# A change to a kernel

A Trainium2 kernel in raw Bass. Each change is traced through the code before it is run; then its result is given, and at the end why.

## The inputs

From the reference program:

~~~python
kernel_name = 'mk_gnn_preln_d1_gnn_r8_954763'
_drawn_inputs = setup_inputs
def setup_inputs(seed: int=0):
    np.random.seed(seed)
    _w = jnp.asarray
    def _rec_inputs():
        import jax
        import jax.numpy as jnp
        _gk = jax.random.key(seed)
        x = -0.000202 + 1 * jax.random.normal(jax.random.fold_in(_gk, 1), (12500, 128), jnp.float32)
        src = jax.random.randint(jax.random.fold_in(_gk, 2), (400000,), 0, 12500, jnp.int32)
        dst = jax.random.randint(jax.random.fold_in(_gk, 3), (400000,), 0, 12500, jnp.int32)
        _o = jnp.argsort(dst, stable=True)
        src = src[_o]
        dst = dst[_o]
        return (x, src, dst)
    x, src, dst = _rec_inputs()
    def _L0_gnn_setup():
        import jax, jax.numpy as jnp
        import numpy as np
        N_NODES = 6250
        N_EDGES = 100000
        DIM = 128
        BN_EPS = 1e-05
        key = jax.random.key(seed)
        ks = jax.random.split(key, 12)
        d = DIM
        s = 1.0 / np.sqrt(d)
        x = jax.random.normal(ks[0], (N_NODES, d), dtype=jnp.float32)
        edge_index = jax.random.randint(ks[1], (2, N_EDGES), 0, N_NODES, dtype=jnp.int64)
        W_msg = jax.random.uniform(ks[2], (d, d), jnp.float32, -s, s)
        b_msg = jax.random.uniform(ks[3], (d,), jnp.float32, -s, s)
        sa = 1.0 / np.sqrt(2 * d)
        W_att = jax.random.uniform(ks[4], (2 * d, 1), jnp.float32, -sa, sa)
        b_att = jax.random.uniform(ks[5], (1,), jnp.float32, -sa, sa)
        W_ih = jax.random.uniform(ks[6], (3 * d, d), jnp.float32, -s, s)
        b_ih = jax.random.uniform(ks[7], (3 * d,), jnp.float32, -s, s)
        W_hh = jax.random.uniform(ks[8], (3 * d, d), jnp.float32, -s, s)
        b_hh = jax.random.uniform(ks[9], (3 * d,), jnp.float32, -s, s)
        gamma = jnp.ones((d,), jnp.float32)
        beta = jnp.zeros((d,), jnp.float32)
        return {'x': x, 'edge_index': edge_index, 'W_msg': W_msg, 'b_msg': b_msg, 'W_att': W_att, 'b_att': b_att, 'W_ih': W_ih, 'b_ih': b_ih, 'W_hh': W_hh, 'b_hh': b_hh, 'gamma': gamma, 'beta': beta}
    _L0_gnn_all = _L0_gnn_setup()
    _L0_gnn_in = {k: v for k, v in _L0_gnn_all.items() if k in ('W_msg', 'b_msg', 'W_att', 'b_att', 'W_ih', 'b_ih', 'W_hh', 'b_hh', 'gamma', 'beta')}
    del _L0_gnn_all
    return {'x': x, 'src': src, 'dst': dst, 'L0_gnn_W_msg': _L0_gnn_in['W_msg'], 'L0_gnn_b_msg': _L0_gnn_in['b_msg'], 'L0_gnn_W_att': _L0_gnn_in['W_att'], 'L0_gnn_b_att': _L0_gnn_in['b_att'], 'L0_gnn_W_ih': _L0_gnn_in['W_ih'], 'L0_gnn_b_ih': _L0_gnn_in['b_ih'], 'L0_gnn_W_hh': _L0_gnn_in['W_hh'], 'L0_gnn_b_hh': _L0_gnn_in['b_hh'], 'L0_gnn_gamma': _L0_gnn_in['gamma'], 'L0_gnn_beta': _L0_gnn_in['beta']}
def setup_inputs(seed=0):
    import zlib
    import numpy as np
    out = dict(_drawn_inputs(seed))
    spreads = {'L0_gnn_gamma': (1.0, 0.2), 'L0_gnn_beta': (0.0, 0.1)}
    factors = {'L0_gnn_b_ih': 4.688, 'L0_gnn_b_hh': 4.889}
    for name, (base, spread) in spreads.items():
        noise = np.random.default_rng([zlib.crc32(name.encode()), seed]).standard_normal(out[name].shape)
        drawn = base * np.exp(spread * noise) if base else spread * noise
        out[name] = jnp.asarray(drawn.astype(out[name].dtype))
    for name, factor in factors.items():
        out[name] = (out[name] * factor).astype(out[name].dtype)
    return out
~~~

## The kernel

This version passes the check below. Parts that the changes do not touch are left out, as marked.

~~~python
from contextlib import ExitStack
import concourse.bass as bass
from concourse import mybir
F32 = mybir.dt.float32
BF16 = mybir.dt.bfloat16
I32 = mybir.dt.int32
U32 = mybir.dt.uint32
ALU = mybir.AluOpType
ACT = mybir.ActivationFunctionType
AX_X = mybir.AxisListType.X
ENGINE = mybir.EngineType
P = 128
CHUNK = 512
TPC = CHUNK // P
EPS = 1e-5
BLOCKS = 52
UNITS = BLOCKS + 1
STEPS_U = 40
SET = 40
GROUP = 10
GROUPS_S = SET // GROUP
SPARSE = 1480
SETS = SPARSE // SET
GROUPS = SPARSE // GROUP
LAST_TILES = 10
WIN = 64
PAIR = 2
PAIRS_B = P // PAIR
BATCH = 8
BEATS = PAIRS_B // BATCH
PER_BEAT = STEPS_U // BEATS
PARTS = 36
PARTS_AT = 3
DENSE_AT = 7
SET_LAG = 2
GRU_AT = (2, 10, 18, 26, 33)
RZ_AT = (8, 16, 23, 32, 39)
U_AT = (10, 18, 25, 34, 40)
N_AT = (13, 21, 28, 37, 43)
NEW_AT = (15, 23, 30, 39, 45)
NEW_BACK_AT = 22
ROWS_RING = 10
GATES_RING = 8
GATES_EARLY = 8
ZEROED = 384
STEP = 128
BOUNDED = "node ids: 0 to the number of nodes by their definition, then held at the first dense node"
def first_tile(u):
    return (SPARSE - LAST_TILES) * u // BLOCKS if u <= BLOCKS else SPARSE
def tiles_before(u, s):
    n = first_tile(u + 1) - first_tile(u)
    return first_tile(u) + (min(s, n) if u == BLOCKS else s * n // STEPS_U)
def tile_at(u, s):
    t = tiles_before(u, s)
    return t if tiles_before(u, s + 1) > t else None
def groups_before(u, s):
    if u == BLOCKS and s > LAST_TILES + SET_LAG:
        return GROUPS
    return GROUPS_S * (max(0, tiles_before(u, s) - SET_LAG) // SET)
def scattered_at(t):
    k, i = t // SET, t % SET
    if k == 0 or i > 3:
        return (t,)
    return ((), (), (t - 2, t - 1), (t - 1, t))[i]
def groups_needed(j):
    return min(GROUPS, 16 * (j // 5) + (6, 9, 12, 15, 18)[j % 5])
def gru_jobs(steps):
    jobs, at, gathered = [], {}, 0
    for u in range(UNITS):
        for slot, s in enumerate(GRU_AT):
            if slot in ((4,) if u == BLOCKS else (1, 3)):
                continue
            ready = sum(1 for j in range(gathered, steps) if groups_needed(j) <= groups_before(u, s))
            if slot == 0 and u >= 2:
                job = ("dense", u - 2)
            elif slot and ready >= (2 if slot == 2 and u < BLOCKS else 1):
                job = ("gather", gathered)
                gathered += 1
            else:
                continue
            at[u, slot] = len(jobs)
            jobs.append(job)
    jobs.append(("dense", BLOCKS - 1))
    jobs += [("gather", j) for j in range(gathered, steps)]
    return jobs, at
def dense_at(u, s):
    return (u + 1, s - DENSE_AT) if s >= DENSE_AT else (u, s + STEPS_U - DENSE_AT)
def slices_of(part, total):
    return range(part * total // PARTS, (part + 1) * total // PARTS)
def up(n, m):
    return -(-n // m) * m
def tiles_of(width):
    return [(j, min(P, width - j * P)) for j in range(-(-width // P))]
def wait_reuse(engine, semaphore, times):
    if not (isinstance(times, int) and times <= 0):
        engine.wait_ge(semaphore, times)
def gnn_program(nc, x, src, dst, W_msg, b_msg, W_att, b_att, W_ih, b_ih, W_hh, b_hh, gamma, beta, out):
    NODES, D = x.shape
    EDGES = src.shape[0]
    assert D == P and EDGES % P == 0
    TILES = EDGES // P
    ROW = D + 1
    WIDE = D + 2
    HI = -(-NODES // P)
    CHUNKS = -(-NODES // CHUNK)
    LAST = NODES - (CHUNKS - 1) * CHUNK
    D0 = NODES - BLOCKS * P
    GEDGES = GROUP * P
    GROWS = GROUPS // 2
    STEPS = -(-D0 // STEP)
    LAST_STEP = D0 - (STEPS - 1) * STEP
    KEYS = 2 * HI
    QCOLS = -(-BLOCKS * PAIRS_B // P)
    QHALF = -(-QCOLS // 2)
    HALVES = (range(0, QHALF), range(QHALF, QCOLS))
    TURNS = -(-QHALF // 4)
    TURNED = 12 + 2 * TURNS
    ALL_TURNED = TURNED + 2 * TURNS
    QTILES = QCOLS * P
    COARSE = next(r for r in range(P, 0, -1) if TILES % r == 0)
    FINE = TILES // COARSE
    JOBS, JOB_AT = gru_jobs(STEPS)
    B_FIRST = up(D0 + P, CHUNK) // P
# ... lines 124 to 128 left out
    table = nc.dram_tensor("node_table", (NODES, ROW), F32, kind="Internal").ap()
    hT_dram = nc.dram_tensor("hT_spill", (P, NODES), F32, kind="Internal").ap()
    b_dram = nc.dram_tensor("dst_scores", (HI * P,), F32, kind="Internal").ap()
    idx_dram = nc.dram_tensor("sparse_src", (P, SPARSE), U32, kind="Internal").ap()
    rel_dram = nc.dram_tensor("sparse_dst", (P, SPARSE), F32, kind="Internal").ap()
    lo_dram = nc.dram_tensor("dense_lo", (P, QTILES), BF16, kind="Internal").ap()
    key_dram = nc.dram_tensor("dense_key", (P, 2 * QTILES), BF16, kind="Internal").ap()
    hn_dram = nc.dram_tensor("dense_new", (P, BLOCKS * P), F32, kind="Internal").ap()
    slow_agg = nc.dram_tensor("slow_agg", (NODES, D), F32, kind="Internal").ap()
    b_row = b_dram.rearrange("(o n) -> o n", o=1)
    b_col = b_dram.rearrange("(n o) -> n o", o=1)
    def width_of(c):
        return LAST if c == CHUNKS - 1 else CHUNK
    with ExitStack() as ctx:
        def sb(name, shape, dt=F32):
            return ctx.enter_context(nc.sbuf_tensor(name, shape, dt))
        def sem(name):
            return ctx.enter_context(nc.semaphore(name))
        def sems(name, n):
            return [sem(f"{name}{i}") for i in range(n)]
        AGG_W = up(D0 + WIN, 4)
        A_W = HI * P
        A1_AT, A0_AT = AGG_W, AGG_W + A_W
        M_AT = A0_AT + A_W
        big = sb("big", [P, M_AT + HI * WIDE])
        def part(at, width, rows=P):
            return big[0:rows, at:at + width]
        agg = part(0, AGG_W)
        LN_AT, KEY_AT = (A0_AT, A1_AT) if BLOCKS % 2 else (A1_AT, A0_AT)
# ... lines 158 to 160 left out
        def place(width, rows=P):
            spot[0] += width
            return part(spot[0] - width, width, rows)
# ... lines 164 to 203 left out
        X_AT = up(NODES, P)
        x_again = part(X_AT, HI * P).rearrange("p (t d) -> p t d", d=P)
        X_EARLY = (A0_AT - X_AT) // CHUNK
        X_DMAS = CHUNKS - 1 + len(tiles_of(LAST))
# ... lines 208 to 223 left out
        s_h = place(P)
        ones_end = place(P)
        ident_end = place(P)
        small = sb("small", [P, 12])
        eps, b_rz, gamma_c, beta_c = small[:, 0:1], small[:, 1:3], small[:, 3:4], small[:, 4:5]
        bad_row, bn_mv, bn = small[:, 5:6], small[:, 6:8], small[:, 8:12]
        ones = sb("ones", [P, P])[:, :]
        ident = sb("ident", [P, P])[:, :]
        lane = sb("lane", [P, WIN])
        lane_lo = sb("lane_lo", [P, P, 2], BF16)
        lane_key = sb("lane_key", [P, KEYS], BF16)
        gates = sb("gates", [P, 6, P])
        b_gates = sb("b_gates", [P, 6])
        group_at = sb("group_at", [1, GROUPS], I32)
        bad = sb("bad", [P, 6])
        bad_all = sb("bad_all", [1, 1], I32)
        set_idx = sb("set_idx", [P, 2, SET], U32)
        set_rel = sb("set_rel", [P, 2, SET])
        set_lo = sb("set_lo", [P, 2, PAIRS_B], BF16)
        set_key = sb("set_key", [P, 2, 2 * PAIRS_B], BF16)
        set_score = sb("set_score", [P, 2, P])
        set_win = sb("set_win", [P, 2, GROUPS_S, WIN])
        row_ring = sb("row_ring", [P, ROWS_RING, ROW])
        gate_ring = sb("gate_ring", [P, GATES_RING, WIN])
        lo_hot = sb("lo_hot", [P, 2, BATCH // 2, P, 2], BF16)
        key_hot = sb("key_hot", [P, 2, BATCH, HI, 2], BF16)
        h_blk = sb("h_blk", [P, 2, P])
        n_blk = sb("n_blk", [P, P])
        z_blk = sb("z_blk", [P, P])
        agg_blk = sb("agg_blk", [P, P])
        bn_all = sb("bn_all", [P, BLOCKS + STEPS, 6])
        ps = ctx.enter_context(nc.psum_tensor("ps", [P, 8, 512], F32))
        AM_BANK, SP_BANK, LANE_BANK, GRU_BANK = 4, 5, 6, 7
        def ps_rows(b, j):
            return ps[:, 2 + 2 * b + j // 2, (j % 2) * 256:(j % 2) * 256 + WIDE]
        def ps_pairs(q, j):
            return ps[:, 2 * (q % 2) + j // 2, (j % 2) * 256:(j % 2) * 256 + KEYS].rearrange("p (h w) -> p h w", w=2)
        def ps_quad(q):
            return ps[:, 2 * (q % 2):2 * (q % 2) + 2, :].rearrange("p b (t k) -> p (b t) k", t=2)[:, :, 0:KEYS].rearrange(
                "p t (h w) -> p h t w", w=2)
        def ps_window(g):
            return ps[:, SP_BANK, (g % GROUPS_S) * WIN:(g % GROUPS_S + 1) * WIN]
        ps_lane_lo = ps[:, LANE_BANK, 0:P]
        ps_lane_key = ps[:, LANE_BANK, P:P + HI]
        def turn_bank(e):
            return 6 + e % 2 if e < 11 else e % 2 if e < TURNED else (AM_BANK, GRU_BANK)[e % 2]
        def gru_sums(w):
            return [ps[:, GRU_BANK, g * P:g * P + w] for g in range(4)]
        table_consts = sem("table_consts")
        gru_consts = sem("gru_consts")
        ones_made = sem("ones_made")
        consts_made = sem("consts_made")
# ... lines 276 to 310 left out
        bad_summed = sem("bad_summed")
        bad_known = sem("bad_known")
        bases_made = sem("bases_made")
        b_rz_made = sem("b_rz_made")
        agg_zeroed = sem("agg_zeroed")
        set_loaded = sems("set_loaded", 2)
        keys_loaded = sems("keys_loaded", 2)
        score_loaded = sems("score_loaded", 2)
        lanes_kept = sem("lanes_kept")
        gathered = sems("gathered", ROWS_RING)
        gates_ready = sem("gates_ready")
        masks_ready = sem("masks_ready")
        tiles_summed = sem("tiles_summed")
        groups_added = sem("groups_added")
        hots_ready = sem("hots_ready")
        pairs_built = sem("pairs_built")
        pairs_kept = sem("pairs_kept")
        gates_dense = sem("gates_dense")
        block_parts = sem("block_parts")
# ... lines 330 to 372 left out
        def if_slow(eng, engine):
            eng.wait_ge(bad_known, 1)
            _, (total,) = nc.values_load_multi_w_load_instructions(
                bad_all[0:1, 0:1], engines=[engine], min_val=0, max_val=EDGES,
                skip_runtime_bounds_check_because="a count of windows: 0 to their number")
            register = eng.alloc_register(f"slow_{engine.name}")
            eng.reg_mov(register, total)
            return eng.If_ne(register, 0)
        def group_bases(first, n, engine):
            _, values = nc.values_load_multi_w_load_instructions(
                group_at[0:1, bass.ds(first, n)], engines=[engine], min_val=0, max_val=D0,
                skip_runtime_bounds_check_because=BOUNDED)
            return list(values)
        def set_ready(engine, k):
            engine.wait_ge(set_loaded[k % 2], 16 * (2 + GROUPS_S) * (k // 2 + 1))
        def keys_ready(engine, b):
            engine.wait_ge(keys_loaded[b % 2], 32 * (b // 2 + 1))
        def nodes_of(k):
            kind, i = JOBS[k]
            return (D0 + i * P, P) if kind == "dense" else (i * STEP, min(STEP, D0 - i * STEP))
        def entry_of(k):
            kind, i = JOBS[k]
            return i if kind == "dense" else BLOCKS + i
        def new_at(k):
            kind, i = JOBS[k]
            at, w = nodes_of(k)
            return h_blk[:, k % 2, :] if kind == "dense" and i < BLOCKS - 2 else part(at, w)
        def job_at(u, s, steps):
            for slot, step in enumerate(steps):
                v = u - (step // STEPS_U)
                if s == step % STEPS_U and (v, slot) in JOB_AT:
                    return JOB_AT[v, slot]
            return None
        def all_slow_tiles(eng, slow_tile):
            slow_tile(0, 0)
            slow_tile(0, 1)
            with eng.Fori(1, TILES // 2) as q:
                slow_tile(q, 0)
                slow_tile(q, 1)
            slow_tile(TILES // 2, 0)
        block = ctx.enter_context(nc.Block())
        @block.sync
        def _(sp):
            def load_x(c):
                wait_reuse(sp, z_done, c - 3)
                if width_of(c) == CHUNK:
                    sp.dma_start(xbuf[:, c % 4, :, :], x[c * CHUNK:(c + 1) * CHUNK, :].rearrange("(t p) d -> p t d", p=P)
                                 ).then_inc(x_loaded[c % 4], 16)
                else:
                    for j, n in tiles_of(LAST):
                        sp.dma_start(xbuf[0:n, c % 4, j, :], x[c * CHUNK + j * P:c * CHUNK + j * P + n, :]
                                     ).then_inc(x_loaded[c % 4], 16)
            def store_h(c):
                sp.wait_ge(h_done, c + 1)
                sp.dma_start(hT_dram[:, c * CHUNK:c * CHUNK + width_of(c)], hbuf[:, c % 2, 0:width_of(c)]
                             ).then_inc(h_stored[c % 2], 16)
            def store_rows(c):
                sp.wait_ge(rows_done, c + 1)
                if width_of(c) == CHUNK:
                    sp.dma_start(table[c * CHUNK:(c + 1) * CHUNK, :].rearrange("(t p) d -> p t d", p=P),
                                 m_all[:, c * TPC:(c + 1) * TPC, 0:ROW]).then_inc(table_stored, 16)
                else:
                    for j, n in tiles_of(LAST):
                        sp.dma_start(table[c * CHUNK + j * P:c * CHUNK + j * P + n, :],
                                     m_all[0:n, c * TPC + j, 0:ROW]).then_inc(table_stored, 16)
            def store_scores(half):
                rows = (slice(0, B_FIRST), slice(B_FIRST, HI))[half]
                sp.wait_ge(edges_kept, 11 + half)
                sp.dma_start(b_dram.rearrange("(h p) -> h p", p=P)[rows, :], b_turned[half]
                             ).then_inc(scores_stored[half], 16)
            def store_dense(half):
                q = HALVES[half]
                sp.wait_ge(edges_kept, (TURNED, ALL_TURNED)[half])
                sp.dma_start(lo_dram[:, q[0] * P:(q[-1] + 1) * P], lo_out[half].bitcast(BF16)[:, 0:len(q) * P]
                             ).then_inc(dense_stored[half], 16)
                sp.dma_start(key_dram[:, 2 * q[0] * P:2 * (q[-1] + 1) * P], key_out[half].bitcast(BF16)[:, 0:2 * len(q) * P]
                             ).then_inc(dense_stored[half], 16)
            def load_set(k):
                sp.dma_start(set_idx[:, k % 2, :], idx_dram[:, k * SET:(k + 1) * SET]).then_inc(set_loaded[k % 2], 16)
                sp.dma_start(set_rel[:, k % 2, :], rel_dram[:, k * SET:(k + 1) * SET]).then_inc(set_loaded[k % 2], 16)
                for g, base in enumerate(group_bases(k * GROUPS_S, GROUPS_S, ENGINE.SP)):
                    sp.dma_start(set_win[:, k % 2, g, :], b_row[:, bass.ds(base, WIN)].broadcast_to((P, WIN))
                                 ).then_inc(set_loaded[k % 2], 16)
            def load_keys(b):
                sp.dma_start(set_lo[:, b % 2, :], lo_dram[:, b * PAIRS_B:(b + 1) * PAIRS_B]).then_inc(keys_loaded[b % 2], 16)
                sp.dma_start(set_key[:, b % 2, :], key_dram[:, 2 * b * PAIRS_B:2 * (b + 1) * PAIRS_B]
                             ).then_inc(keys_loaded[b % 2], 16)
            def load_score(b):
                sp.dma_start(set_score[:, b % 2, :], b_row[:, D0 + b * P:D0 + (b + 1) * P].broadcast_to((P, P))
                             ).then_inc(score_loaded[b % 2], 16)
            def load_h(k):
                at, w = nodes_of(k)
                sp.dma_start(h_blk[:, k % 2, 0:w], hT_dram[:, at:at + w]).then_inc(h_loaded[k % 2], 16)
            def after_new(k):
                kind, b = JOBS[k]
                sp.wait_ge(new_done, k + 1)
                if kind == "dense" and b < BLOCKS - 2:
                    sp.dma_start(hn_dram[:, b * P:(b + 1) * P], h_blk[:, k % 2, :]).then_inc(new_stored, 16)
                    sp.wait_ge(new_stored, 16 * (b + 1))
                if k + 2 < len(JOBS):
                    load_h(k + 2)
# ... lines 474 to 516 left out
            def x_rows(c):
                return x[c * CHUNK:(c + 1) * CHUNK, :].rearrange("(p t) d -> p t d", t=TPC)
            def load_x_again(c):
                if width_of(c) == CHUNK:
                    sp.dma_start(x_again[:, c * TPC:(c + 1) * TPC, :], x_rows(c)).then_inc(x_back, 16)
                else:
                    for j, n in tiles_of(LAST):
                        sp.dma_start(x_again[0:n, c * TPC + j, :], x[c * CHUNK + j * P:c * CHUNK + j * P + n, :]
                                     ).then_inc(x_back, 16)
            def free_part(b, end):
                h = -(-(end - (LN_AT, KEY_AT)[b % 2]) // P)
                return next(i for i in range(PARTS) if slices_of(i, HI).stop >= h)
            def x_parts(b, s):
                chunks = range(X_EARLY) if b == BLOCKS - 2 else range(X_EARLY, CHUNKS)
                return [c for c in chunks if free_part(b, X_AT + (c + 1) * CHUNK) + PARTS_AT == s]
            for u in range(UNITS):
# ... lines 533 to 538 left out
                for s in range(STEPS_U):
                    t = tile_at(u, s)
                    if t is not None and t % SET == 0 and t and t // SET + 1 < SETS:
                        sp.wait_ge(tiles_summed, t)
                        load_set(t // SET + 1)
                    k = job_at(u, s, NEW_AT)
                    if k is not None:
                        after_new(k)
                    if u == BLOCKS - 1 and s == NEW_BACK_AT:
                        sp.wait_ge(block_parts, PARTS * (BLOCKS - 2) + free_part(BLOCKS - 2, D0 + (BLOCKS - 2) * P) + 1)
                        sp.dma_start(part(D0 + P, (BLOCKS - 3) * P), hn_dram[:, P:(BLOCKS - 2) * P]).then_inc(new_back, 16)
                    for c in x_parts(u - 1, s) if u >= BLOCKS - 1 else ():
                        sp.wait_ge(block_parts, PARTS * (u - 1) + s - PARTS_AT + 1)
                        load_x_again(c)
                    if u == BLOCKS and s == LAST_TILES + SET_LAG + 1:
                        sp.wait_ge(groups_added, GROUPS)
                        sp.dma_start(part(D0, P), hn_dram[:, 0:P]).then_inc(new_back, 16)
            with if_slow(sp, ENGINE.SP):
                sp.wait_ge(new_back, 32)
                sp.wait_ge(new_done, len(JOBS))
                sp.wait_ge(slow_zeroed, 1)
                for t in range(HI):
                    n = min(P, NODES - t * P)
                    sp.dma_start(slow_agg[t * P:t * P + n, :], s_zero[0:n, :]).then_inc(slow_cleared, 16)
                sp.wait_ge(slow_cleared, 16 * HI)
                def slow_tile(q, par):
                    t = 2 * q + par
                    wait_reuse(sp, slow_scattered[1 - par], (q + par) * 16)
                    sp.sem_inc(waits_passed, 1)
                    sp.dma_start(s_edge_i[:, 0:1], src[bass.ds(t * P, P)].rearrange("(e o) -> e o", o=1)
                                 ).then_inc(slow_src[par], 16)
                    sp.dma_start(s_edge_i[:, 1:2], dst[bass.ds(t * P, P)].rearrange("(e o) -> e o", o=1)
                                 ).then_inc(slow_dst[par], 16)
                    sp.dma_start(s_dstrow_i, dst[bass.ds(t * P, P)].rearrange("(o e) -> o e", o=1).broadcast_to((P, P))
                                 ).then_inc(slow_dsts[par], 16)
# ... lines 574 to 576 left out
                def slow_step(k, at, w, dense):
                    wait_reuse(sp, slow_new, k)
                    sp.sem_inc(waits_passed, 1)
                    if dense is not None:
                        wait_reuse(sp, slow_stored, dense * 16)
                        sp.sem_inc(waits_passed, 1)
                    sp.dma_start(s_nodes[0:w, :], slow_agg[bass.ds(at, w), :]).then_inc(slow_nodes, 16)
                    sp.dma_start(s_h[:, 0:w], hT_dram[:, bass.ds(at, w)]).then_inc(slow_nodes, 16)
                    if dense is not None:
                        sp.wait_ge(slow_new, k + 1)
                        sp.sem_inc(waits_passed, 1)
                        sp.dma_start(hn_dram[:, bass.ds(dense * P, P)], s_h).then_inc(slow_stored, 16)
# ... lines 589 to 607 left out
            sp.wait_ge(o_stored, 16 * (CHUNKS - 1 + len(tiles_of(LAST))))
        @block.gpsimd
        def _(pool):
            nc.gpsimd.memset(ones, 1.0).then_inc(ones_made, 1)
            nc.gpsimd.memset(eps[:, :], EPS).then_inc(consts_made, 1)
            nc.gpsimd.memset(b_table[:, D:ROW], 0.0).then_inc(consts_made, 1)
            nc.gpsimd.memset(bad[:, :], 0.0).then_inc(consts_made, 1)
            nc.gpsimd.iota(q_at, [[PAIR * P, QCOLS]], base=D0, channel_multiplier=PAIR,
                           allow_small_or_imprecise_dtypes=True).then_inc(consts_made, 1)
            nc.gpsimd.iota(lane[:, :], [[1, WIN]], base=0, channel_multiplier=0,
                           allow_small_or_imprecise_dtypes=True).then_inc(consts_made, 1)
            nc.gpsimd.iota(lane_lo[:, :, :], [[1, P], [0, 2]], base=0, channel_multiplier=0,
                           allow_small_or_imprecise_dtypes=True).then_inc(consts_made, 1)
            nc.gpsimd.iota(lane_key[:, :], [[1, KEYS]], base=0, channel_multiplier=0,
                           allow_small_or_imprecise_dtypes=True).then_inc(consts_made, 1)
            nc.gpsimd.memset(m_all[:, HI - 1, :], 0.0).then_inc(consts_made, 1)
            nc.gpsimd.memset(agg[:, 0:ZEROED], 0.0).then_inc(consts_made, 1)
            pool.wait_ge(ones_made, 1)
            nc.gpsimd.affine_select(out=ident, in_=ones, compare_op=ALU.is_equal, fill=0.0, base=0,
                                    pattern=[[1, P]], channel_multiplier=-1).then_inc(consts_made, 1)
            nc.gpsimd.memset(row_next, float(NODES)).then_inc(q_line_made, 1)
            nc.gpsimd.iota(starts[:, FINE:FINE + 1], [[0, 1]], base=0, channel_multiplier=FINE,
                           allow_small_or_imprecise_dtypes=True).then_inc(q_line_made, 1)
            nc.gpsimd.iota(q_line, [[PAIR, QCOLS * P]], base=D0, channel_multiplier=0,
                           allow_small_or_imprecise_dtypes=True).then_inc(q_line_made, 1)
            def found(c):
                return bass.IndirectOffsetOnAxis(ap=q_idx.bitcast(U32)[:, c:c + 1], axis=0)
            def half_of(buffers, half, width):
                n = len(HALVES[half])
                return buffers[half].bitcast(I32)[:, 0:n * width].rearrange("p (c e) -> p c e", e=width)
            by_tile = dst.rearrange("(t e) -> t e", e=P)
            for half in range(2):
                rows = half_of(wins, half, P)
                pool.wait_ge(tiles_found, half + 1)
                for i, c in enumerate(HALVES[half]):
                    nc.gpsimd.indirect_dma_start(rows[:, i, :], None, by_tile, found(c)).then_inc(tile_gathered[half], 16)
            for half in range(2):
                pool.wait_ge(tile_gathered[half], 16 * len(HALVES[half]))
# ... lines 646 to 651 left out
            for t in range(SPARSE):
                if t % SET == 0:
                    set_ready(pool, t // SET)
                wait_reuse(pool, tiles_summed, t + 1 - ROWS_RING)
                nc.gpsimd.indirect_dma_start(
                    row_ring[:, t % ROWS_RING, :], None, table,
                    bass.IndirectOffsetOnAxis(ap=set_idx[:, t // SET % 2, t % SET:t % SET + 1], axis=0)
                ).then_inc(gathered[t % ROWS_RING], 16)
            pool.wait_ge(block_parts, PARTS * BLOCKS)
            nc.gpsimd.memset(ones_end, 1.0).then_inc(ident_made, 1)
            pool.wait_ge(ident_made, 1)
            nc.gpsimd.affine_select(out=ident_end, in_=ones_end, compare_op=ALU.is_equal, fill=0.0, base=0,
                                    pattern=[[1, P]], channel_multiplier=-1).then_inc(ident_made, 1)
            with if_slow(pool, ENGINE.Pool):
                pool.wait_ge(slow_cleared, 16 * HI)
                def slow_tile(q, par):
                    def edge(i):
                        return bass.IndirectOffsetOnAxis(ap=s_idx[:, i:i + 1], axis=0)
                    pool.wait_ge(slow_idx, 2 * q + (par + 1))
                    pool.sem_inc(waits_passed, 1)
                    nc.gpsimd.indirect_dma_start(s_row, None, table, edge(0)).then_inc(slow_rows[par], 16)
                    nc.gpsimd.indirect_dma_start(s_score, None, b_col, edge(1)).then_inc(slow_scores[par], 16)
                    nc.gpsimd.indirect_dma_start(s_agg, None, slow_agg, edge(1)).then_inc(slow_aggs[par], 16)
                    pool.wait_ge(slow_made, 2 * q + (par + 1))
                    pool.sem_inc(waits_passed, 1)
                    nc.gpsimd.indirect_dma_start(slow_agg, edge(1), s_new, None).then_inc(slow_scattered[par], 16)
                all_slow_tiles(pool, slow_tile)
        @block.scalar
        def _(act):
# ... lines 681 to 704 left out
            def cast_lo(half):
                act.wait_ge(lo_made, half + 1)
                cols = slice(0, len(HALVES[half]) * P)
                nc.scalar.copy(near[half][:, cols], near[half].bitcast(I32)[:, cols]).then_inc(lo_cast, 1)
# ... lines 709 to 760 left out
            def gate(t):
                wait_reuse(act, tiles_summed, t + 1 - GATES_RING)
                if t % SET == 0:
                    set_ready(act, t // SET)
                act.wait_ge(gathered[t % ROWS_RING], 16 * (t // ROWS_RING + 1))
                nc.scalar.activation(gate_ring[:, t % GATES_RING, :], set_win[:, t // SET % 2, t % SET // GROUP, :], ACT.Sigmoid,
                                     bias=row_ring[:, t % ROWS_RING, D:ROW]).then_inc(gates_ready, 1)
            def dense_gate(b, h):
                return nc.scalar.activation(a_buf[b % 2][:, h, :], set_score[:, b % 2, :], ACT.Sigmoid, bias=m_all[:, h, D:ROW])
            def gru_rz(k, w):
                act.wait_ge(gru_summed, k + 1)
                wait_reuse(act, new_done, k)
                nc.scalar.activation(n_blk[:, 0:w], gru_sums(w)[0], ACT.Sigmoid, bias=b_rz[:, 0:1])
                nc.scalar.activation(z_blk[:, 0:w], gru_sums(w)[1], ACT.Sigmoid, bias=b_rz[:, 1:2]).then_inc(rz_done, 1)
            def gru_n(k, w):
                act.wait_ge(u_done, k + 1)
                nc.scalar.activation(n_blk[:, 0:w], n_blk[:, 0:w], ACT.Tanh, bias=b_gates[:, 2:3]).then_inc(n_done, 1)
# ... lines 778 to 820 left out
                def slow_tile(q, par):
                    act.wait_ge(slow_rows[par], q * 16 + 16)
                    act.wait_ge(slow_scores[par], q * 16 + 16)
                    nc.scalar.activation(s_att, s_row[:, D:ROW], ACT.Sigmoid, bias=s_score).then_inc(slow_att, 1)
                all_slow_tiles(act, slow_tile)
                def slow_step(k, w):
                    act.wait_ge(slow_sums, k + 1)
                    nc.scalar.activation(n_blk[:, 0:w], gru_sums(w)[0], ACT.Sigmoid, bias=b_rz[:, 0:1])
                    nc.scalar.activation(z_blk[:, 0:w], gru_sums(w)[1], ACT.Sigmoid, bias=b_rz[:, 1:2]
                                         ).then_inc(slow_rz, 1)
                    act.wait_ge(slow_u, k + 1)
                    nc.scalar.activation(n_blk[:, 0:w], n_blk[:, 0:w], ACT.Tanh, bias=b_gates[:, 2:3]).then_inc(slow_n, 1)
# ... lines 833 to 848 left out
        def _(dve):
            made = [0]
            def link(ins):
                made[0] += 1
                ins.then_inc(line, 1)
                dve.wait_ge(line, made[0])
            def at(row, width):
                return row.unsqueeze(2).broadcast_to((P, row.shape[1], width))
            def cols_of(half):
                return slice(HALVES[half][0], HALVES[half][-1] + 1)
            def grid(buffer, half, width):
                n = len(HALVES[half])
                return buffer[:, 0:n * width].rearrange("p (c e) -> p c e", e=width)
            def find_starts():
                dve.wait_ge(starts_loaded, 64)
                dve.wait_ge(q_line_made, 3)
                nc.vector.tensor_copy(starts[:, 0:FINE], dst_tiles.rearrange("r (f e) -> r f e", e=P)[:, :, 0])
                link(nc.vector.tensor_copy(row_first, dst_tiles[:, 0:1]))
                nc.vector.memset(row_first[0:1, :], -1.0)
                link(nc.vector.tensor_copy(row_next[0:COARSE - 1, :], next_i[0:COARSE - 1, :]))
            def count_below(half, rows, width):
                cols, below = cols_of(half), grid(cmps, half, width)
                link(nc.vector.tensor_tensor(below, grid(rows.bitcast(I32), half, width), at(q_at[:, cols], width), ALU.is_lt))
                link(nc.vector.tensor_reduce(q_cnt[:, cols], below, AX_X, ALU.add))
                return cols
# ... lines 874 to 887 left out
            def find_firsts(half):
                dve.wait_ge(tile_gathered[half], 16 * len(HALVES[half]))
                cols = count_below(half, wins[half], P)
                link(nc.vector.scalar_tensor_tensor(out=q_first[:, cols], in0=q_tile[:, cols], scalar=float(P),
                                                    in1=q_cnt[:, cols], op0=ALU.mult, op1=ALU.add))
                nc.vector.tensor_scalar(q_idx.bitcast(U32)[:, cols], q_first[:, cols], float(EDGES - P), None, ALU.min
                                        ).then_inc(firsts_found, 1)
            def make_keys(half):
# ... lines 896 to 911 left out
                nc.vector.scalar_tensor_tensor(out=window, in0=window, scalar=200.0, in1=cmps[:, 0:n],
                                               op0=ALU.mult, op1=ALU.add).then_inc(key_made, 1)
                dve.wait_ge(key_made, half + 1)
            def sparse_windows():
# ... lines 916 to 993 left out
            dve.wait_ge(gru_consts, 16 * 10)
            nc.vector.tensor_tensor(b_rz[:, :], b_gates[:, 0:2], b_gates[:, 3:5], ALU.add).then_inc(b_rz_made, 1)
            make_keys(0)
            make_keys(1)
            dve.wait_ge(line, made[0])
            nc.vector.tensor_reduce(bad_row[:, :], bad[:, :], AX_X, ALU.add).then_inc(bad_counted, 1)
            def lo_hots(b, batch):
                first = batch * BATCH
                nc.vector.tensor_tensor(
                    lo_hot[:, batch % 2, :, :, :], ps_lane_lo.bitcast(BF16).rearrange("p (l w) -> p l w", w=2).unsqueeze(1).broadcast_to(
                        (P, BATCH // 2, P, 2)),
                    set_lo[:, b % 2, first:first + BATCH].rearrange("p (j w) -> p j w", w=2).unsqueeze(2).broadcast_to(
                        (P, BATCH // 2, P, 2)), ALU.is_equal)
            def key_hots(b, batch):
                first = 2 * batch * BATCH
                nc.vector.tensor_tensor(
                    key_hot[:, batch % 2, :, :, :],
                    ps_lane_key.bitcast(BF16).rearrange("p (h w) -> p h w", w=2).unsqueeze(1).broadcast_to(
                        (P, BATCH, HI, 2)),
                    set_key[:, b % 2, first:first + 2 * BATCH].rearrange("p (j w) -> p j w", w=2).unsqueeze(2).broadcast_to(
                        (P, BATCH, HI, 2)), ALU.is_equal).then_inc(hots_ready, 1)
            def next_batch(u, beat):
                b, batch = (u, beat + 1) if beat + 1 < BEATS else (u + 1, 0)
                return (b, batch) if b < BLOCKS else None
            def mask(t):
                dve.wait_ge(gates_ready, t + 1)
                hot = gate_ring[:, t % GATES_RING, :]
                nc.vector.scalar_tensor_tensor(out=hot, in0=lane[:, :], scalar=set_rel[:, t // SET % 2, t % SET:t % SET + 1],
                                               in1=hot, op0=ALU.is_equal, op1=ALU.mult).then_inc(masks_ready, 1)
            def add_group(g, base):
                if g % GROUPS_S == 0:
                    dve.wait_ge(tiles_summed, (g // GROUPS_S + 1) * SET)
                wait_reuse(dve, groups_added, g)
                window = agg[:, bass.ds(base, WIN)]
                nc.vector.tensor_tensor(window, ps_window(g), window, ALU.add).then_inc(groups_added, 1)
            def set_bases(k):
                return group_bases(k * GROUPS_S, GROUPS_S, ENGINE.DVE)
            def add_set(k, bases):
                for i, base in enumerate(bases):
                    add_group(k * GROUPS_S + i, base)
            def keep_pairs(b, q):
                if q == 0:
                    dve.wait_ge(gates_dense, b + 1)
                dve.wait_ge(pairs_built, b * (2 * BEATS) + (q + 1))
                a = a_buf[b % 2][:, :, q * BATCH:(q + 1) * BATCH].rearrange("p h (t w) -> p h t w", w=2)
                nc.vector.tensor_tensor(a, ps_quad(q), a, ALU.mult).then_inc(pairs_kept, 1)
            def keep_block(b):
                dve.wait_ge(block_parts, b * PARTS + PARTS)
                if ("dense", b - 1) in JOBS:
                    dve.wait_ge(gru_summed, JOBS.index(("dense", b - 1)) + 1)
                nc.vector.tensor_copy(agg_blk[:, :], ps[:, AM_BANK, 0:P]).then_inc(block_kept, 1)
            def gru_u(k, w):
                dve.wait_ge(rz_done, k + 1)
                t = n_blk[:, 0:w]
                nc.vector.scalar_tensor_tensor(out=t, in0=gru_sums(w)[3], scalar=b_gates[:, 5:6], in1=t,
                                               op0=ALU.add, op1=ALU.mult).then_inc(gru_line, 1)
                dve.wait_ge(gru_line, k * 4 + 1)
                nc.vector.tensor_tensor(t, gru_sums(w)[2], t, ALU.add).then_inc(u_done, 1)
            def gru_new(k, w, new, entry):
                dve.wait_ge(n_done, k + 1)
                h = h_blk[:, k % 2, 0:w]
                nc.vector.tensor_tensor(h, h, n_blk[:, 0:w], ALU.subtract).then_inc(gru_line, 1)
                dve.wait_ge(gru_line, k * 4 + 2)
                nc.vector.tensor_tensor(h, z_blk[:, 0:w], h, ALU.mult).then_inc(gru_line, 1)
                dve.wait_ge(gru_line, k * 4 + 3)
                nc.vector.tensor_tensor(new, n_blk[:, 0:w], h, ALU.add).then_inc(gru_line, 1)
                dve.wait_ge(gru_line, k * 4 + 4)
                nc.vector.bn_stats(bn_all[:, entry, :], new).then_inc(new_done, 1)
            dve.wait_ge(edges_kept, 11)
            nc.vector.tensor_copy(ps_lane_lo, lane_lo[:, :, :].rearrange("p l w -> p (l w)").bitcast(F32))
            nc.vector.tensor_copy(ps_lane_key, lane_key[:, :].bitcast(F32)).then_inc(lanes_kept, 1)
            keys_ready(dve, 0)
            dve.wait_ge(lanes_kept, 1)
            lo_hots(0, 0)
            key_hots(0, 0)
            bases = ()
            for u in range(UNITS):
                builds = u < BLOCKS
                for s in range(STEPS_U):
                    beat, i = s // PER_BEAT, s % PER_BEAT
                    t = tile_at(u, s)
                    if t is not None:
                        if t % SET == 0:
                            set_ready(dve, t // SET)
                        if t % SET == SET_LAG - 1 and t > SET:
                            add_set(t // SET - 1, bases)
                        mask(t)
                    if u == BLOCKS and s == LAST_TILES + SET_LAG:
                        add_set(SETS - 1, bases)
                    if s == 1 and u > 1:
                        keep_block(u - 2)
                    if i == 1 and beat and builds:
                        keep_pairs(u, 2 * beat - 1)
                    if s == 1 and u:
                        keep_pairs(u - 1, 2 * BEATS - 1)
                    if builds and i in (2, 3) and next_batch(u, beat):
                        b, batch = next_batch(u, beat)
                        if i == 2:
# ... lines 1092 to 1125 left out
            with if_slow(dve, ENGINE.DVE):
                nc.vector.memset(s_zero, 0.0).then_inc(slow_zeroed, 1)
                def slow_tile(q, par):
# ... lines 1129 to 1140 left out
                    dve.wait_ge(slow_aggs[par], q * 16 + 16)
                    nc.vector.tensor_tensor(s_new, ps[:, SP_BANK, 0:P], s_agg, ALU.add).then_inc(slow_made, 1)
                all_slow_tiles(dve, slow_tile)
                def slow_step(k, w, new, entry):
                    dve.wait_ge(slow_turned, k + 1)
                    nc.vector.tensor_copy(agg_blk[:, 0:w], ps[:, SP_BANK, 0:w]).then_inc(slow_kept, 1)
                    dve.wait_ge(slow_rz, k + 1)
                    t = n_blk[:, 0:w]
                    nc.vector.scalar_tensor_tensor(out=t, in0=gru_sums(w)[3], scalar=b_gates[:, 5:6], in1=t,
                                                   op0=ALU.add, op1=ALU.mult).then_inc(slow_line, 1)
                    dve.wait_ge(slow_line, k * 4 + (TILES + 1))
                    nc.vector.tensor_tensor(t, gru_sums(w)[2], t, ALU.add).then_inc(slow_u, 1)
                    dve.wait_ge(slow_n, k + 1)
                    nc.vector.tensor_tensor(s_h[:, 0:w], s_h[:, 0:w], t, ALU.subtract).then_inc(slow_line, 1)
                    dve.wait_ge(slow_line, k * 4 + (TILES + 2))
                    nc.vector.tensor_tensor(s_h[:, 0:w], z_blk[:, 0:w], s_h[:, 0:w], ALU.mult).then_inc(slow_line, 1)
                    dve.wait_ge(slow_line, k * 4 + (TILES + 3))
                    nc.vector.tensor_tensor(new, t, s_h[:, 0:w], ALU.add).then_inc(slow_line, 1)
                    dve.wait_ge(slow_line, k * 4 + (TILES + 4))
                    nc.vector.bn_stats(bn_all[:, bass.ds(entry, 1), :].rearrange("p o s -> p (o s)"), new
# ... lines 1161 to 1191 left out
        def _(pe):
# ... lines 1193 to 1221 left out
            def read_starts(half):
                pe.wait_ge(tile_hots, half + 1)
                for i in range(len(HALVES[half])):
                    last = nc.tensor.matmul(ps[:, 6 + half, i * (FINE + 1):(i + 1) * (FINE + 1)],
                                            near[half][0:COARSE, i * P:(i + 1) * P], starts, start=True, stop=True)
                last.then_inc(starts_read, 1)
# ... lines 1228 to 1253 left out
                    turn_edges(10)
            for e in range(11, TURNED):
                turn_edges(e)
            pe.wait_ge(b_rz_made, 1)
            pe.wait_ge(edges_kept, TURNED)
            def scatter(t):
                g = t // GROUP
                pe.wait_ge(masks_ready, t + 1)
                if t % SET == 0:
                    wait_reuse(pe, groups_added, g)
                nc.tensor.matmul(ps_window(g), row_ring[:, t % ROWS_RING, 0:D],
                                 gate_ring[:, t % GATES_RING, :], start=t % GROUP == 0, stop=t % GROUP == GROUP - 1
                                 ).then_inc(tiles_summed, 1)
            def build(b, q):
                batch = q // 2
                pe.wait_ge(hots_ready, b * BEATS + batch + 1)
                wait_reuse(pe, pairs_kept, b * (2 * BEATS) + (q - 1))
                for j in range(4):
                    t = 4 * (q % 2) + j
                    last = nc.tensor.matmul(ps_pairs(q, j), lo_hot[:, batch % 2, t // 2, :, t % 2], key_hot[:, batch % 2, t, :, :],
                                            start=True, stop=True)
                last.then_inc(pairs_built, 1)
            def block_part(b, h):
                return nc.tensor.matmul(ps[:, AM_BANK, 0:P], m_all[:, h, 0:D], a_buf[b % 2][:, h, :],
                                        start=h == 0, stop=h == HI - 1)
            def gru_sum(total, w, a, h):
                *rz_sums, i_n, h_n = total
                for g, both in enumerate(rz_sums):
                    nc.tensor.matmul(both, gates[:, 3 + g, :], h, start=True, stop=False)
                    nc.tensor.matmul(both, gates[:, g, :], a, start=False, stop=True)
                nc.tensor.matmul(h_n, gates[:, 5, :], h, start=True, stop=True)
                return nc.tensor.matmul(i_n, gates[:, 2, :], a, start=True, stop=True)
            def gru(k):
                kind, i = JOBS[k]
                at, w = nodes_of(k)
                pe.wait_ge(h_loaded[k % 2], 16 * (k // 2 + 1))
                wait_reuse(pe, u_done, k)
                if kind == "dense":
                    pe.wait_ge(block_kept, i + 1)
                    a = agg_blk[:, :]
                else:
                    pe.wait_ge(groups_added, groups_needed(i))
                    a = agg[:, at:at + w]
                gru_sum(gru_sums(w), w, a, h_blk[:, k % 2, 0:w]).then_inc(gru_summed, 1)
# ... lines 1298 to 1324 left out
            with if_slow(pe, ENGINE.PE):
                def slow_tile(q, par):
                    pe.wait_ge(slow_msg, 2 * q + (par + 1))
                    nc.tensor.matmul(ps[:, SP_BANK, 0:P], s_same, s_msg, start=True, stop=True).then_inc(slow_summed, 1)
                all_slow_tiles(pe, slow_tile)
                def slow_step(k, w):
                    pe.wait_ge(slow_nodes, 32 * k + 32)
                    nc.tensor.transpose(ps[:, SP_BANK, 0:w], s_nodes[0:w, :], ident_end[0:w, 0:w]).then_inc(slow_turned, 1)
                    pe.wait_ge(slow_kept, k + 1)
                    gru_sum(gru_sums(w), w, agg_blk[:, 0:w], s_h[:, 0:w]).then_inc(slow_sums, 1)
# ... lines 1335 to 1350 left out
_INS = ['x', 'src', 'dst', 'L0_gnn_W_msg', 'L0_gnn_b_msg', 'L0_gnn_W_att', 'L0_gnn_b_att', 'L0_gnn_W_ih',
        'L0_gnn_b_ih', 'L0_gnn_W_hh', 'L0_gnn_b_hh', 'L0_gnn_gamma', 'L0_gnn_beta']
def kernel(**inputs):
# ... lines 1354 to 1359 left out
    for name in _INS:
        a = _np.ascontiguousarray(inputs[name])
        arrays[f"in_{name}_dram"] = a
        args.append(nc.dram_tensor(f"in_{name}_dram", a.shape, _mybir.dt.from_np(a.dtype), kind="ExternalInput").ap())
    shape = inputs['x'].shape
    args.append(nc.dram_tensor("out_0_dram", shape, _mybir.dt.float32, kind="ExternalOutput").ap())
# ... lines 1366 to 1369 left out
~~~

## The check

Each version is built for the chip and then run in the instruction-level simulator with its race detector on. The run must end, and the outputs must be finite and agree with the reference within bounds. A version can fail by a data race, a semaphore race, a deadlock, NaN or inf, wrong values, a read of memory that it has not written, or a refusal by the build. The simulator fills memory that was never written with NaN and refuses most reads of bytes that still belong to an earlier tile. The race detector takes semaphore waits and drains, with what follows from them, as order. Queue order serves between TensorE's matmuls and transposes, except in the row-tile case below; on another engine it does not order a compute instruction's write after an earlier compute instruction's read, whatever the distance. It also counts as data races, when nothing orders them, two engines on one PSUM bank and 32-partition quadrant, reads included; two matmuls from different row tiles of one tiling mode into one bank and quadrant; and two Pool instructions in which different Q7 cores both read or both write the same 16 partitions, the cores being counted from each operand's start partition. A wait on an engine's compute instruction covers its earlier compute instructions. Most reads of SBUF or PSUM bytes last written under another tensor's name are refused, padding included.

## Change 1, to the kernel above

~~~diff
--- before.py
+++ after.py
@@ -33,6 +33,7 @@
 PARTS_AT = 3
 DENSE_AT = 7
 SET_LAG = 2
+ADDED_LAG = SET_LAG + GROUPS_S
 GRU_AT = (2, 10, 18, 26, 33)
 RZ_AT = (8, 16, 23, 32, 39)
 U_AT = (10, 18, 25, 34, 40)
@@ -54,14 +55,14 @@
     t = tiles_before(u, s)
     return t if tiles_before(u, s + 1) > t else None
 def groups_before(u, s):
-    if u == BLOCKS and s > LAST_TILES + SET_LAG:
+    if u == BLOCKS and s > LAST_TILES + ADDED_LAG:
         return GROUPS
-    return GROUPS_S * (max(0, tiles_before(u, s) - SET_LAG) // SET)
+    return GROUPS_S * (max(0, tiles_before(u, s) - ADDED_LAG) // SET)
 def scattered_at(t):
     k, i = t // SET, t % SET
-    if k == 0 or i > 3:
+    if k == 0 or i > 1:
         return (t,)
-    return ((), (), (t - 2, t - 1), (t - 1, t))[i]
+    return ((), (t - 1, t))[i]
 def groups_needed(j):
     return min(GROUPS, 16 * (j // 5) + (6, 9, 12, 15, 18)[j % 5])
 def gru_jobs(steps):
@@ -230,8 +231,10 @@
         ones = sb("ones", [P, P])[:, :]
         ident = sb("ident", [P, P])[:, :]
         lane = sb("lane", [P, WIN])
-        lane_lo = sb("lane_lo", [P, P, 2], BF16)
-        lane_key = sb("lane_key", [P, KEYS], BF16)
+        lanes = sb("lanes", [P, GROUPS_S * WIN])
+        lane_lo = lanes[:, 0:P].bitcast(BF16).rearrange("p (l w) -> p l w", w=2)
+        lane_key = lanes[:, P:P + HI].bitcast(BF16)
+        set_sums = lanes[:, :].rearrange("p (g n) -> p g n", n=WIN)
         gates = sb("gates", [P, 6, P])
         b_gates = sb("b_gates", [P, 6])
         group_at = sb("group_at", [1, GROUPS], I32)
@@ -263,6 +266,7 @@
                 "p t (h w) -> p h t w", w=2)
         def ps_window(g):
             return ps[:, SP_BANK, (g % GROUPS_S) * WIN:(g % GROUPS_S + 1) * WIN]
+        ps_lanes = ps[:, LANE_BANK, 0:P + HI]
         ps_lane_lo = ps[:, LANE_BANK, 0:P]
         ps_lane_key = ps[:, LANE_BANK, P:P + HI]
         def turn_bank(e):
@@ -317,6 +321,7 @@
         keys_loaded = sems("keys_loaded", 2)
         score_loaded = sems("score_loaded", 2)
         lanes_kept = sem("lanes_kept")
+        sums_kept = sem("sums_kept")
         gathered = sems("gathered", ROWS_RING)
         gates_ready = sem("gates_ready")
         masks_ready = sem("masks_ready")
@@ -550,7 +555,7 @@
                     for c in x_parts(u - 1, s) if u >= BLOCKS - 1 else ():
                         sp.wait_ge(block_parts, PARTS * (u - 1) + s - PARTS_AT + 1)
                         load_x_again(c)
-                    if u == BLOCKS and s == LAST_TILES + SET_LAG + 1:
+                    if u == BLOCKS and s == LAST_TILES + ADDED_LAG + 1:
                         sp.wait_ge(groups_added, GROUPS)
                         sp.dma_start(part(D0, P), hn_dram[:, 0:P]).then_inc(new_back, 16)
             with if_slow(sp, ENGINE.SP):
@@ -616,9 +621,9 @@
                            allow_small_or_imprecise_dtypes=True).then_inc(consts_made, 1)
             nc.gpsimd.iota(lane[:, :], [[1, WIN]], base=0, channel_multiplier=0,
                            allow_small_or_imprecise_dtypes=True).then_inc(consts_made, 1)
-            nc.gpsimd.iota(lane_lo[:, :, :], [[1, P], [0, 2]], base=0, channel_multiplier=0,
+            nc.gpsimd.iota(lane_lo, [[1, P], [0, 2]], base=0, channel_multiplier=0,
                            allow_small_or_imprecise_dtypes=True).then_inc(consts_made, 1)
-            nc.gpsimd.iota(lane_key[:, :], [[1, KEYS]], base=0, channel_multiplier=0,
+            nc.gpsimd.iota(lane_key, [[1, KEYS]], base=0, channel_multiplier=0,
                            allow_small_or_imprecise_dtypes=True).then_inc(consts_made, 1)
             nc.gpsimd.memset(m_all[:, HI - 1, :], 0.0).then_inc(consts_made, 1)
             nc.gpsimd.memset(agg[:, 0:ZEROED], 0.0).then_inc(consts_made, 1)
@@ -1021,16 +1026,16 @@
                 nc.vector.scalar_tensor_tensor(out=hot, in0=lane[:, :], scalar=set_rel[:, t // SET % 2, t % SET:t % SET + 1],
                                                in1=hot, op0=ALU.is_equal, op1=ALU.mult).then_inc(masks_ready, 1)
             def add_group(g, base):
-                if g % GROUPS_S == 0:
-                    dve.wait_ge(tiles_summed, (g // GROUPS_S + 1) * SET)
+                dve.wait_ge(sums_kept, g // GROUPS_S + 1)
                 wait_reuse(dve, groups_added, g)
                 window = agg[:, bass.ds(base, WIN)]
-                nc.vector.tensor_tensor(window, ps_window(g), window, ALU.add).then_inc(groups_added, 1)
+                nc.vector.tensor_tensor(window, set_sums[:, g % GROUPS_S, :], window, ALU.add).then_inc(groups_added, 1)
             def set_bases(k):
                 return group_bases(k * GROUPS_S, GROUPS_S, ENGINE.DVE)
-            def add_set(k, bases):
-                for i, base in enumerate(bases):
-                    add_group(k * GROUPS_S + i, base)
+            def keep_set(k):
+                dve.wait_ge(tiles_summed, (k + 1) * SET)
+                wait_reuse(dve, groups_added, k * GROUPS_S)
+                nc.vector.tensor_copy(lanes[:, :], ps[:, SP_BANK, 0:GROUPS_S * WIN]).then_inc(sums_kept, 1)
             def keep_pairs(b, q):
                 if q == 0:
                     dve.wait_ge(gates_dense, b + 1)
@@ -1060,8 +1065,7 @@
                 dve.wait_ge(gru_line, k * 4 + 4)
                 nc.vector.bn_stats(bn_all[:, entry, :], new).then_inc(new_done, 1)
             dve.wait_ge(edges_kept, 11)
-            nc.vector.tensor_copy(ps_lane_lo, lane_lo[:, :, :].rearrange("p l w -> p (l w)").bitcast(F32))
-            nc.vector.tensor_copy(ps_lane_key, lane_key[:, :].bitcast(F32)).then_inc(lanes_kept, 1)
+            nc.vector.tensor_copy(ps_lanes, lanes[:, 0:P + HI]).then_inc(lanes_kept, 1)
             keys_ready(dve, 0)
             dve.wait_ge(lanes_kept, 1)
             lo_hots(0, 0)
@@ -1076,10 +1080,15 @@
                         if t % SET == 0:
                             set_ready(dve, t // SET)
                         if t % SET == SET_LAG - 1 and t > SET:
-                            add_set(t // SET - 1, bases)
+                            keep_set(t // SET - 1)
                         mask(t)
+                        if t > SET and SET_LAG <= t % SET < ADDED_LAG:
+                            i = t % SET - SET_LAG
+                            add_group((t // SET - 1) * GROUPS_S + i, bases[i])
                     if u == BLOCKS and s == LAST_TILES + SET_LAG:
-                        add_set(SETS - 1, bases)
+                        keep_set(SETS - 1)
+                        for i, base in enumerate(bases):
+                            add_group((SETS - 1) * GROUPS_S + i, base)
                     if s == 1 and u > 1:
                         keep_block(u - 2)
                     if i == 1 and beat and builds:
@@ -1260,7 +1269,7 @@
                 g = t // GROUP
                 pe.wait_ge(masks_ready, t + 1)
                 if t % SET == 0:
-                    wait_reuse(pe, groups_added, g)
+                    wait_reuse(pe, sums_kept, t // SET)
                 nc.tensor.matmul(ps_window(g), row_ring[:, t % ROWS_RING, 0:D],
                                  gate_ring[:, t % GATES_RING, :], start=t % GROUP == 0, stop=t % GROUP == GROUP - 1
                                  ).then_inc(tiles_summed, 1)
~~~

### Trace

1. The hunks in order.
 - New constant `ADDED_LAG = SET_LAG + GROUPS_S` = 6.
 - `groups_before` uses 6 instead of 2, and `scattered_at` defers only tile i=0. The first feeds the job list, the second the PE order.
 - `lane_lo` and `lane_key` become views of one tensor `lanes` [128, 256] F32, and `set_sums` views all of it.
 - `ps_lanes` is bank 6, columns 0:226.
 - New semaphore `sums_kept`.
 - SP's reload of `part(D0, P)` moves from s=13 to s=17 of u=52.
 - The two iotas write the views.
 - `add_group` reads SBUF `set_sums`. `add_set` is gone, and `keep_set` copies bank 5, columns 0:256, to `lanes`.
 - One copy fills `ps_lanes` where two did.
 - The DVE loop calls `keep_set` at i=1 and one `add_group` at each of i=2..5. The last set is done whole at u=52, s=12.
 - `scatter` waits on `sums_kept` for t//SET instead of `groups_added`.

2. Shapes. HI = ceil(12500/128) = 98 and KEYS = 196. `lanes[:, 0:128].bitcast(BF16)` is 256 elements, viewed [128, 128, 2], which fits the pattern `[[1, P], [0, 2]]`. `lanes[:, 128:226].bitcast(BF16)` is 196 elements, which fits `[[1, KEYS]]`. The views end at column 226 of 256. `set_sums` is [128, 4, 64]. All are legal.

3. Who writes `lanes` before its first read? The iotas write columns 0:226, and the copy reads `lanes[:, 0:P + HI]`, exactly those, under the same tensor name. Columns 226:256 are first written by `keep_set`, which writes all 256 before any `set_sums` read. The number of `consts_made` increments is unchanged, so the earlier waits keep their meaning; the line on which DVE waits for it is left out. No unwritten read follows.

4. The single copy to bank 6 is 226 F32 words, 904 of 2048 bytes, at a 4-byte dtype, as the Trainium skill's PSUM page requires for a VectorE write. The data is bf16 pairs carried as F32 words, as before. `dve.wait_ge(edges_kept, 11)` still stands in front: turns e=0..10 use banks 6 and 7 and later ones do not. `lanes_kept` still gets one increment, and the wait for 1 precedes `lo_hots`.

5. Can `keep_set(0)` overwrite `lanes` while the copy to PSUM still reads it? Queue order would not cover that on DVE. `dve.wait_ge(lanes_kept, 1)` follows the copy in DVE's own stream, so the read is finished. For k=0 the `groups_added` wait is skipped, and nothing else printed reads the lanes. Closed.

6. Can `keep_set(k)` overwrite sums still being added? It waits `groups_added` for 4k: k=1 waits 4, and k=36 waits 144. Groups 0..4k-1 have then read `set_sums`. Closed by `wait_reuse(dve, groups_added, k * GROUPS_S)`.

7. Does each add see the new copy? Group g waits `sums_kept` for g//4+1: g=0..3 wait 1, and g=144..147 wait 37. `keep_set` calls occur at t=41, 81, ..., 1441 (sets 0..35) and at u=52, s=12 (set 36), giving 37 increments. Consecutive windows may overlap in `agg`, and `wait_reuse(dve, groups_added, g)` orders them. Both inputs start at partition 0 in SBUF, so the skill's two-quadrant VectorE hazard does not arise.

8. Bank 5, PE against DVE. `keep_set(0)` waits `tiles_summed` 40, so tiles 0..39 are complete. PE's next bank-5 write is `scatter(40)`, which waits `sums_kept` 1, posted by the copy itself. At t=1440 it waits 36. Adds no longer touch PSUM, so dropping the PE wait on `groups_added` removes no needed order there. All 256 columns are written: four groups of ten tiles, each begun with `start=True` at t % 10 == 0. No bank conflict.

9. `scattered_at` coverage: t=40 gives none, t=41 gives (40, 41), t=42 gives (42,). The last tile 1479 has i=39 and gives itself. Every tile occurs once and in order. The semaphore counts are plain monotone totals, each posted by one engine, so no semaphore race appears.

10. Deadlock at t=41? DVE needs `scatter(39)`, issued on PE two tiles earlier. PE's `scatter(40)` at t=41 needs `keep_set(0)`, which DVE issues before `mask(41)`. PE already has to wait for `mask(41)` in that step, so the added wait reaches no further along DVE. Gate 41 needs `tiles_summed` 34 and row 41 needs 32, both met with 40 done. No cycle. SP's wait for `tiles_summed` at t=40 is for 40, also met.

11. `groups_before`: set k-1's last add falls at tile 40k+5, and (n-6)//40 reaches k when n=40k+6 tiles have passed. A job is thus never placed ahead of its adds in DVE's order. At u=52, s=2 and s=10 give n=1472 and 1480, both 144 groups; s=18 > 16 gives 148, after the adds of s=12. D0 = 5844, so there are 46 gather jobs. Job 45 needs min(148, 150) = 148, available from s=18 or in the tail.

12. Do shifted gather jobs break parity or rings? Every engine derives k from the same `JOBS` and `JOB_AT`, and dense jobs keep slot 0. `h_blk[:, k % 2]` is reloaded only in `after_new(k)`. PE still waits `groups_needed(i)` itself. A skipped slot only delays a gather; slot 4 or the tail takes it.

13. SP at s=17 waits `groups_added` 148, posted at DVE s=12, before writing columns 5844..5971, which the last windows may reach. `after_new` at s=15 now precedes it; that is block 50, which is not stored to `hn_dram`. Consumers of `new_back` after the loop other than SP's `sp.wait_ge(new_back, 32)` are left out, but its count is unchanged.

14. Do `bases[i]` still belong to the right set at t=42..45? The assignment `bases = set_bases(...)` is in left-out lines the diff does not alter. It must load set k after the old use at 40k+1. If it ran in tiles i=2..5 the adds would take wrong columns; at later tiles it is right. The printed lines do not settle this, and it remains the doubt.

15. SBUF. `big` is 43736 words = 174944 bytes. The other printed tensors sum to 33036 bytes, `lanes` at 1024 included. The total is 207980 against about 208 KiB usable (224 KiB less 16 KiB, per the Trainium skill's SBUF page). Growth is 1024 - 904 = 120 bytes, which fits, unless left-out lines hold large tensors. One more semaphore is small, though the full count is not printed.

16. Weighing up: no printed line yields a fault. The riskiest new access is `keep_set` writing `lanes` over both the lane constants and the preceding sums, closed by `dve.wait_ge(lanes_kept, 1)` and the `groups_added` wait for 4k. PE's reuse of bank 5 is closed by `wait_reuse(pe, sums_kept, t // SET)`. The remaining risk is the unseen reload point of `bases`, which would show as wrong values. The forecast is that the version passes.

Verdict before the run: it passes the check (chance of passing: 87 in 100).

### Result

The version failed with a data race.

~~~text
RaceCondition: Single-core race (core 0)
WRITE(key_hot) without proper synchronization with prior op READ(key_hot) which is PE instruction #519, but this WRITE is only synchronized with PE instructions through #514.
Prior Instruction I-31183 :  PE Matmult wait:S[pairs_kept]>=24 out=[dt.float32@ps_set+1024:[[4096, 128], [1, 196]]] in=[dt.bfloat16@key_hot_set+784:[[3136, 128], [1, 196]], dt.bfloat16@lo_hot_set+512:[[2048, 128], [2, 128]]] start_tensor_calc=True stop_tensor_calc=True tile_size=(128, 128) tile_position=(0, 0) 
Current Instruction I-21575 : DVE TensorTensor out=[dt.bfloat16@key_hot_set:[[3136, 128], [1, 1568]]] in=[dt.bfloat16@ps_set+6400:[[8192, 128], [0, 8], [1, 196]], dt.bfloat16@set_key_set+224:[[256, 128], [2, 8], [0, 98], [1, 2]]] op=AluOpType.is_equal  update:S[hots_ready]++1
~~~

## Trying a fix

The read is the first matmul of `build(1, 9)`: `pairs_kept` 24 = 16 + 9 - 1, `key_hot` offset 784 = 4 * 196. The write is `key_hots(1, 6)`: `set_key` offset 224 = 128 + 96. `keep_pairs(1, 9)`, due at u=1, s=26 with its wait for `pairs_built` 26, closes that reuse.

Change 1 rebinds the step's `i`, set by `beat, i = s // PER_BEAT, s % PER_BEAT`, in `i = t % SET - SET_LAG`. Tile 45 falls at s=25, where beat is 5 and `i` should be 0. It becomes 3, so `i in (2, 3)` passes and the left-out `key_hots` call likely runs early. Tiles 42 to 44, at s=21, 22 and 24, likewise falsify `i`.

The repair must leave `i` alone. The last set's `for i, base` makes the same slip. Extra waits would leave the schedule wrong.

~~~diff
--- before.py
+++ after.py
@@ -1084,10 +1084,10 @@
                         mask(t)
                         if t > SET and SET_LAG <= t % SET < ADDED_LAG:
-                            i = t % SET - SET_LAG
-                            add_group((t // SET - 1) * GROUPS_S + i, bases[i])
+                            turn = t % SET - SET_LAG
+                            add_group((t // SET - 1) * GROUPS_S + turn, bases[turn])
                     if u == BLOCKS and s == LAST_TILES + SET_LAG:
                         keep_set(SETS - 1)
-                        for i, base in enumerate(bases):
-                            add_group((SETS - 1) * GROUPS_S + i, base)
+                        for turn, base in enumerate(bases):
+                            add_group((SETS - 1) * GROUPS_S + turn, base)
                     if s == 1 and u > 1:
                         keep_block(u - 2)
~~~

With `turn` in both places, `i` stays s % 5. `keep_pairs(1, 9)` again runs at s=26, before the batch 6 hots, and each batch is built once, so `hots_ready` keeps its count. No wait, semaphore or byte is added. The first fault may hide another: `bases` could be reloaded in the left-out lines between the first and last add of a set. That is the main risk; otherwise a pass is expected. Chance of passing: 82 in 100.

The patched version passed the check.

The run confirms that rebinding `i` was the fault and that leaving it alone cures it; the patched version was not run on a chip. The patch adds no wait and gives up no overlap or part of the change. `bases` held in this run. The `turn` in the last set's loop was not tested alone; `builds` is false there, so no printed branch below it changes course with `i`. That `key_hots` ran early rests on a left-out call, which the try called likely.

## Why change 1 failed

The rule is Python's: a name assigned in a branch or as a loop variable is the function's own name, so later branches in the same trip read the new value. It matters here because `i` decides at build time where instructions are issued.

Before the change, queue position protected these lines: with `i` intact, the `pairs_built` wait in `keep_pairs` stands in DVE's stream ahead of the hots that reuse the slot. By the Trainium skill's overview, engines are ordered only by semaphores, so a chip may be harmed too.

The trace in hindsight. No step visited the name `i`. Step 1 listed "one `add_group` at each of i=2..5" and step 14 quoted `bases[i]`, but neither looked at the loop's other use of `i`. The context line just below, `if i == 1 and beat and builds:`, and the printed `beat, i = s // PER_BEAT, s % PER_BEAT` would have shown it. Running t=42 to 45 at u=1 gives `i` changed from 1, 2, 4, 0 to 0, 1, 2, 3, so `keep_pairs(1, 7)` slips from s=21 to s=22. `keep_pairs(1, 9)` stays at s=26 in both versions; at s=25 the 3 opens the branch `i in (2, 3)` one step ahead of it.

Step 16's "no printed line yields a fault" does not hold. Step 4 also errs: from `TURNED` on, odd turns use `GRU_BANK`, bank 7, though the lanes in bank 6 are untouched. Step 14's doubt about `bases` was not the cause: the patched version changes only the name.

To carry over. When an edit adds an assignment or a loop variable inside a long unrolled loop, check whether that name is already live there and read further down. If it is, recompute the later branches for the trips concerned.
